# A change to a kernel

A Trainium2 kernel in Tile for eight cores. Each change is traced through the code before it is run; then its result is given, and at the end why.

## The inputs

From the reference program:

~~~python
kernel_name = 'mk_conv_attn_hybrid_d2_conv_nchw512_r4_565495'
~~~

The reference program's inputs, by name, type and shape, before any split over the cores:

~~~text
x: bfloat16 [8, 128, 16, 16]
L0_conv_wq: bfloat16 [64, 128]
L0_conv_bq: bfloat16 [64]
L0_conv_wk: bfloat16 [64, 128]
L0_conv_bk: bfloat16 [64]
L0_conv_wv: bfloat16 [128, 128]
L0_conv_wkm: bfloat16 [1, 128]
L0_conv_bkm: bfloat16 [1]
L0_conv_gamma: bfloat16 [1]
L1_attn_q_w: bfloat16 [128, 128]
L1_attn_q_b: bfloat16 [128]
L1_attn_k_w: bfloat16 [128, 128]
L1_attn_k_b: bfloat16 [128]
L1_attn_v_w: bfloat16 [128, 128]
L1_attn_v_b: bfloat16 [128]
L1_attn_out_w: bfloat16 [128, 128]
L1_attn_out_b: bfloat16 [128]
L1_ffn_router_w: bfloat16 [128, 8]
L1_ffn_w1: bfloat16 [8, 128, 256]
L1_ffn_w2: bfloat16 [8, 256, 128]
L1_ffn_w3: bfloat16 [8, 128, 256]
~~~

## The kernel

This version passes the check below.

~~~python
import math
from concourse import bass, mybir
from concourse.libnrt import (
    PhysicalAddress,
    get_dma_mask_from_physical,
    logical_to_physical_core_id,
)
BF = mybir.dt.bfloat16
F32 = mybir.dt.float32
ALU = mybir.AluOpType
ACT = mybir.ActivationFunctionType
AX = mybir.AxisListType
ENG = mybir.EngineType
ORDER = """
xo0@D mtmm@P+11 xtr0@P mt@D umm@P xte0@D gmm0@P u@D gamc@D g0@A wvtr@P+2 sim0@P wvT@A nmax0@D vm00@P+2 xo1@D
vm10@P exp0@A gmm1@P+2 vm01@P ve10@A g1@D ptr0@P+2 rs0@D sim1@P+1 ve00@A pte0@D nmax1@D ve01@A av0@P+3 vm11@P
exp1@A x10@D xtr1@P awtr@P+1 xte1@D ve11@A bn0@D ptr1@P rs1@D ag0@D awT@A pte1@D pw0@G av1@P+2 x11@D xn0@D
tbl@A bn1@D ltr0@P+3 ag1@D lte0@D pw1@G qkv0@P+3 q0@D k0@A xn1@D v0@A prB0@D ltr1@P+4 lte1@D den0@P sB0@P
rdm0@D qkv1@P rdr0@D TB0@D q1@A rx0@G k1@A rbm0@P prA1@D v1@A num0@P prB1@G rbe0@D sA1@P att0@D TA1@D ao0@P+1
den1@P+2 x20@D sB1@P rdm1@D bm0@D ym0@P+1 rdr1@D ah0@D TB1@D rx1@G pv0@G rbm1@P+2 num1@P rbe1@D yn0@D att1@D
ytr0@P ao1@P xt0@A xf0@A x21@D gp20@P lg0@P bm1@D gp30@P sg20@A m80@D gp00@P+1 ah1@D nb0@D pv1@G sg30@A mk0@D
gp10@P+1 th0@A sg00@A cm0@D yn1@D cbA0@P+2 sg10@A ytr1@P cbB0@P xsA0@D xf1@A xt1@A lg1@P csB0@A gp11@P m81@D
up10@P nb1@D sg11@A xsB0@G up00@P mk1@D hb10@D th1@A gp01@P cm1@D hb00@D dn10@P sg01@A up30@P cbB1@P hb30@D
up20@P csB1@A dn00@P hb20@D cbA1@P dn30@P gp31@P xsA1@D dn20@P sg31@A gp21@P xsB1@D up01@P fi0@D sg21@A up11@P
hb01@D ym1@P up21@P hb11@D dn01@P up31@P hb21@D dn11@P hb31@D dn21@P dn31@P fi1@A
"""
def input_shard_spec():
    return {}
def kernel(tc, ins, outs):
    nc = tc.nc
    out = outs[0]
    x = ins["x"].rearrange("b c h w -> c b (h w)")
    with (
        tc.tile_pool(name="const", bufs=1) as cp,
        tc.tile_pool(name="work", bufs=1) as wp,
        tc.tile_pool(name="psa", bufs=2, space=bass.MemoryType.PSUM) as pa_,
        tc.tile_pool(name="psb", bufs=2, space=bass.MemoryType.PSUM) as pb_,
        tc.tile_pool(name="psm", bufs=3, space=bass.MemoryType.PSUM) as pm,
        tc.tile_pool(name="psy", bufs=1, space=bass.MemoryType.PSUM) as py,
    ):
        t = {}
        b = {}
        warm = [0]
        def bank(name, tag, dt=F32):
            pool, g = {"c0": (pa_, "c0"), "c1": (pb_, "c1"), "m": (pm, "m"), "y": (py, "y")}[tag]
            tl = pool.tile([128, 512 if dt == F32 else 1024], dt, tag=g, name=g)
            b[name] = tl
            for _ in range(warm[0]):
                dst = tl[:, 0:256] if dt == F32 else tl[:].bitcast(F32)[:, 0:256]
                nc.tensor.matmul(dst, lhsT=t["zero"][:, 0:128], rhs=t["zero"][:], start=True, stop=True)
            return tl
        def wt(shape, dt, name):
            t[name] = wp.tile(shape, dt, name=name)
            return t[name]
        def load(eng, name, shape, src, dt=BF):
            t[name] = cp.tile(shape, dt, name=name)
            eng.dma_start(out=t[name][:], in_=src)
            return t[name]
        pid = nc.vector.partition_id()
        xh = [cp.tile([128, 4, 256], BF, name=f"xh{i}") for i in range(2)]
        w_aps = {n: ins[f"L1_ffn_{n}"] for n in ("w1", "w2", "w3")}
        zero = t["zero"] = cp.tile([128, 256], BF, name="zero")
        ident = cp.tile([128, 128], BF, name="ident")
        identh = cp.tile([128, 128], BF, name="identh")
        identf = cp.tile([128, 128], F32, name="identf")
        blk = cp.tile([128, 128], BF, name="blk")
        wd = cp.tile([128, 8, 128], BF, name="wd")
        b3 = blk[:].rearrange("p (h d) -> p h d", d=16)
        ones = cp.tile([1, 128], BF, name="ones")
        mhalf = cp.tile([128, 1], F32, name="mhalf")
        eps5 = cp.tile([128, 1], F32, name="eps5")
        kpad = cp.tile([128, 352], BF, name="kpad")
        vpad = cp.tile([128, 352], BF, name="vpad")
        every = [cp.tile([128, 8, 128], BF, name=f"every{i}") for i in range(2)]
        abf = cp.tile([128, 3], F32, name="abf")
        rwf = cp.tile([128, 8], F32, name="rwf")
        aw, ab = {}, {}
        with tc.manual_schedule():
            nc.sync.dma_start(out=xh[0][:], in_=x[:, 0:4, :])
            wq = load(nc.gpsimd, "wq", [64, 128], ins["L0_conv_wq"][:, :])
            wk = load(nc.scalar, "wk", [64, 128], ins["L0_conv_wk"][:, :])
            wkm = load(nc.sync, "wkm", [128, 1], ins["L0_conv_wkm"].rearrange("o c -> c o"))
            bq = load(nc.sync, "bq", [64, 1], ins["L0_conv_bq"].rearrange("(p o) -> p o", o=1))
            gam = load(nc.scalar, "gam", [128, 1], ins["L0_conv_gamma"][:].partition_broadcast(128))
            wv = load(nc.sync, "wv", [128, 128], ins["L0_conv_wv"][:, :])
            nc.sync.dma_start(out=xh[1][:], in_=x[:, 4:8, :])
            nc.scalar.preload_act_table_set("exp_and_others")
            nc.vector.memset(ident[:], 1.0)
            nc.vector.memset(zero[:], 0.0)
            nc.vector.memset(blk[:], 1.0)
            nc.gpsimd.affine_select(out=ident[:], in_=ident[:], compare_op=ALU.is_equal, fill=0.0,
                                    base=0, pattern=[[-1, 128]], channel_multiplier=1)
            nc.gpsimd.affine_select(out=b3, in_=b3, compare_op=ALU.is_ge, fill=0.0, base=0,
                                    pattern=[[-16, 8], [0, 16]], channel_multiplier=1)
            nc.gpsimd.affine_select(out=b3, in_=b3, compare_op=ALU.is_ge, fill=0.0, base=15,
                                    pattern=[[16, 8], [0, 16]], channel_multiplier=-1)
            nc.vector.memset(ones[:], 1.0)
            nc.vector.memset(mhalf[:], -0.5)
            nc.vector.memset(eps5[:], 1e-5)
            nc.vector.memset(kpad[:, 0:96], 0.0)
            nc.vector.memset(vpad[:, 0:96], 0.0)
            nc.vector.tensor_copy(identf[:], ident[:])
            nc.vector.tensor_scalar_mul(identh[:], ident[:], 0.5)
            for d in range(8):
                nc.vector.tensor_scalar_mul(wd[:, d, :], blk[:], math.cos(math.pi / 16 * d))
            for n in ("q", "k", "v", "out"):
                aw[n] = load(nc.sync, f"{n}_w", [128, 128], ins[f"L1_attn_{n}_w"][:, :])
            for n in ("q", "k", "v"):
                ab[n] = load(nc.gpsimd, f"{n}_b", [128, 1], ins[f"L1_attn_{n}_b"].rearrange("(p o) -> p o", o=1))
            ob = load(nc.gpsimd, "out_b", [1, 128], ins["L1_attn_out_b"].rearrange("(o p) -> o p", o=1))
            rw = load(nc.sync, "rw", [128, 8], ins["L1_ffn_router_w"][:, :])
            w1 = load(nc.sync, "w1", [128, 8, 256], w_aps["w1"].rearrange("e d f -> d e f"))
            w3 = load(nc.sync, "w3", [128, 8, 256], w_aps["w3"].rearrange("e d f -> d e f"))
            w2 = load(nc.sync, "w2", [128, 8, 2, 128], w_aps["w2"].rearrange("e (p j) d -> p e j d", j=2))
            for i in range(2):
                nc.gpsimd.memset(every[i][:], 0.0)
            for i, n in enumerate(("q", "k", "v")):
                nc.gpsimd.tensor_copy(abf[:, i:i + 1], ab[n][:])
            nc.gpsimd.tensor_copy(rwf[:], rw[:])
            with tc.collective(replica_groups=[list(range(8))], shared_outs=[every[0][:], every[1][:]], sems=2) as cc:
                def cpy(e, dst, src):
                    if e == "A":
                        nc.scalar.copy(dst, src)
                    elif e == "D":
                        nc.vector.tensor_copy(dst, src)
                    else:
                        nc.gpsimd.tensor_copy(dst, src)
                def addb(e, dst, src, bias, relu=False):
                    if e == "A":
                        nc.scalar.activation(dst, src, ACT.Relu if relu else ACT.Identity, bias=bias)
                    elif relu:
                        nc.vector.tensor_scalar(dst, src, bias, 0.0, ALU.add, ALU.max)
                    else:
                        nc.vector.tensor_scalar_add(dst, src, bias)
                S = {}
                def step(fn):
                    S[fn.__name__] = fn
                    return fn
                mm = nc.tensor.matmul
                tr = nc.tensor.transpose
                vec = nc.vector
                def win(tl, r0, n):
                    a = tl[:, 32 * r0:32 * r0 + 128]
                    return bass.AP(a.tensor, a.offset, [a.ap[0], [32, n], [1, 128]])
                @step
                def mtmm(e):
                    ps = bank("mt", "m")
                    mm(ps[:, 0:128], lhsT=wq[:], rhs=wk[:], start=True, stop=True)
                @step
                def umm(e):
                    mm(bank("u", "c1")[:, 0:1], lhsT=wk[:], rhs=bq[:], start=True, stop=True)
                @step
                def gamc(e):
                    cpy(e, wt([128, 1], F32, "gamf")[:], gam[:])
                @step
                def mt(e):
                    vec.tensor_scalar_mul(wt([128, 128], BF, "mt")[:], b["mt"][:, 0:128], 0.125)
                @step
                def u(e):
                    vec.scalar_tensor_tensor(wt([128, 1], F32, "u")[:], b["u"][:, 0:1], 0.125, wkm[:], ALU.mult, ALU.add)
                @step
                def wvtr(e):
                    tr(bank("wv", "m", BF)[:, 0:128], wv[:], ident[:])
                @step
                def wvT(e):
                    nc.scalar.activation(wt([128, 128], BF, "wvT")[:], b["wv"][:, 0:128], ACT.Copy, scale=t["gamf"][:])
                @step
                def awtr(e):
                    ps = bank("aw", "m", BF)
                    for i, n in enumerate(("q", "k", "v", "out")):
                        tr(ps[:, i * 128:(i + 1) * 128], aw[n][:], ident[:])
                @step
                def awT(e):
                    cpy(e, wt([128, 4, 128], BF, "awT")[:].rearrange("p a b -> p (a b)"), b["aw"][:, 0:512])
                @step
                def tbl(e):
                    nc.scalar.activation(wt([128, 1], F32, "dummy")[:], t["x11"][:, 0:1], ACT.Silu)
                @step
                def xo(e, h):
                    vec.tensor_copy(wt([128, 4, 32], BF, f"xo{h}")[:], xh[h][:, :, bass.ds(pid * 32, 32)])
                def xof(h):
                    return t[f"xo{h}"][:].rearrange("p b m -> p (b m)")
                @step
                def gmm(e, h):
                    mm(bank(f"g{h}", f"c{h}")[:, 0:128], lhsT=t["mt"][:], rhs=xof(h), start=True, stop=True)
                @step
                def g(e, h):
                    addb(e, wt([128, 128], BF, f"g{h}")[:], b[f"g{h}"][:, 0:128], t["u"][:])
                @step
                def sim(e, h):
                    ps = bank(f"sim{h}", f"c{h}")
                    for j in range(4):
                        mm(ps[32 * j:32 * j + 32, 0:256], lhsT=t[f"g{h}"][:, j * 32:(j + 1) * 32], rhs=xh[h][:, j, :],
                           start=True, stop=True)
                @step
                def nmax(e, h):
                    vec.tensor_reduce(wt([128, 1], F32, f"nmax{h}")[:], b[f"sim{h}"][:, 0:256], axis=AX.X, op=ALU.max, negate=True)
                @step
                def exp(e, h):
                    nc.scalar.activation(wt([128, 256], BF, f"P{h}")[:], b[f"sim{h}"][:, 0:256], ACT.Exp, bias=t[f"nmax{h}"][:],
                                         accum_out=wt([128, 1], F32, f"ssum{h}")[:])
                @step
                def rs(e, h):
                    vec.reciprocal(wt([128, 1], F32, f"rs{h}")[:], t[f"ssum{h}"][:])
                def vmm(p, h):
                    ps = bank(f"v{p}{h}", "m")
                    for i in range(4):
                        j, hh = divmod(p * 4 + i, 2)
                        mm(ps[:, i * 128:(i + 1) * 128], lhsT=xh[h][:, j, hh * 128:(hh + 1) * 128], rhs=t["wvT"][:],
                           start=True, stop=True)
                def vev(e, p, h):
                    cpy(e, wt([128, 4, 128], BF, f"vT{p}{h}")[:].rearrange("p a o -> p (a o)"), b[f"v{p}{h}"][:])
                S["vm0"] = lambda e, h: vmm(0, h)
                S["vm1"] = lambda e, h: vmm(1, h)
                S["ve0"] = lambda e, h: vev(e, 0, h)
                S["ve1"] = lambda e, h: vev(e, 1, h)
                @step
                def xtr(e, h):
                    tr(bank(f"xt{h}", "m", BF)[:, 0:128], xof(h), ident[:])
                @step
                def xte(e, h):
                    cpy(e, wt([128, 128], BF, f"xT{h}")[:], b[f"xt{h}"][:, 0:128])
                @step
                def ptr(e, h):
                    ps = bank(f"pt{h}", f"c{h}", BF)
                    for i in range(2):
                        tr(ps[:, i * 128:(i + 1) * 128], t[f"P{h}"][:, i * 128:(i + 1) * 128], ident[:])
                @step
                def pte(e, h):
                    cpy(e, wt([128, 2, 128], BF, f"PT{h}")[:].rearrange("p a b -> p (a b)"), b[f"pt{h}"][:, 0:256])
                @step
                def av(e, h):
                    ps = bank(f"av{h}", f"c{h}")
                    for j in range(4):
                        for i in range(2):
                            mm(ps[32 * j:32 * j + 32, 0:128], lhsT=t[f"PT{h}"][:, i, 32 * j:32 * j + 32],
                               rhs=t[f"vT{j // 2}{h}"][:, 2 * (j % 2) + i, :], start=(i == 0), stop=(i == 1))
                @step
                def x1(e, h):
                    vec.scalar_tensor_tensor(wt([128, 128], F32, f"x1{h}")[:], b[f"av{h}"][:, 0:128], t[f"rs{h}"][:], t[f"xT{h}"][:],
                                             ALU.mult, ALU.add)
                def bn(src, tag):
                    vec.bn_stats(wt([128, 6], F32, f"st{tag}")[:], src)
                def ag(tag):
                    vec.bn_aggr(wt([128, 2], F32, f"mv{tag}")[:], t[f"st{tag}"][:])
                def pw(tag):
                    ve = wt([128, 1], F32, f"ve{tag}")
                    nc.gpsimd.tensor_tensor(ve[:], t[f"mv{tag}"][:, 1:2], eps5[:], ALU.add)
                    nc.gpsimd.tensor_tensor(wt([128, 1], F32, f"rstd{tag}")[:], ve[:], mhalf[:], ALU.pow)
                def norm(dst, src, tag):
                    vec.tensor_scalar(dst, src, t[f"mv{tag}"][:, 0:1], t[f"rstd{tag}"][:], ALU.subtract, ALU.mult)
                S["bn"] = lambda e, h: bn(t[f"x1{h}"][:], f"a{h}")
                S["ag"] = lambda e, h: ag(f"a{h}")
                S["pw"] = lambda e, h: pw(f"a{h}")
                S["xn"] = lambda e, h: norm(wt([128, 128], BF, f"xn{h}")[:], t[f"x1{h}"][:], f"a{h}")
                S["bm"] = lambda e, h: bn(t[f"x2{h}"][:], f"b{h}")
                S["ah"] = lambda e, h: ag(f"b{h}")
                S["pv"] = lambda e, h: pw(f"b{h}")
                S["yn"] = lambda e, h: norm(wt([128, 128], F32, f"yn{h}")[:], t[f"x2{h}"][:], f"b{h}")
                @step
                def ltr(e, h):
                    tr(bank(f"l{h}", f"c{h}", BF)[:, 0:128], t[f"xn{h}"][:], ident[:])
                @step
                def lte(e, h):
                    cpy(e, wt([128, 128], BF, f"lT{h}")[:], b[f"l{h}"][:, 0:128])
                @step
                def qkv(e, h):
                    ps = bank(f"qkv{h}", f"c{h}")
                    for i in range(3):
                        mm(ps[:, i * 128:(i + 1) * 128], lhsT=t["awT"][:, i, :], rhs=t[f"lT{h}"][:], start=True, stop=True)
                @step
                def q(e, h):
                    addb(e, wt([128, 128], BF, f"q{h}")[:], b[f"qkv{h}"][:, 0:128], abf[:, 0:1], relu=True)
                @step
                def k(e, h):
                    addb(e, kpad[:, 96 + 128 * h:224 + 128 * h], b[f"qkv{h}"][:, 128:256], abf[:, 1:2], relu=True)
                @step
                def v(e, h):
                    addb(e, vpad[:, 96 + 128 * h:224 + 128 * h], b[f"qkv{h}"][:, 256:384], abf[:, 2:3])
                def first(grp, h):
                    return 4 if grp == "B" and h == 1 else 0
                def groups(h):
                    return "B" if h == 0 else "AB"
                def pr(e, grp, h):
                    dst = wt([128, 4, 128], BF, f"pr{grp}{h}")
                    qb = t[f"q{h}"][:].unsqueeze(1).to_broadcast([128, 4, 128])
                    (vec if e == "D" else nc.gpsimd).tensor_tensor(dst[:], qb, win(kpad, first(grp, h), 4), ALU.mult)
                def dist(grp, i):
                    return (7 if grp == "A" else 3) - i
                def smm(grp, h):
                    ps = bank(f"s{grp}{h}", f"c{h}")
                    for i in range(4):
                        mm(ps[:, i * 128:(i + 1) * 128], lhsT=wd[:, dist(grp, i), :], rhs=t[f"pr{grp}{h}"][:, i, :],
                           start=True, stop=True)
                def tmul(grp, h):
                    vec.tensor_tensor(wt([128, 4, 128], BF, f"T{grp}{h}")[:], b[f"s{grp}{h}"][:].rearrange("p (a c) -> p a c", c=128),
                                      win(vpad, first(grp, h), 4), ALU.mult)
                for grp in "AB":
                    S["pr" + grp] = lambda e, h, grp=grp: pr(e, grp, h)
                    S["s" + grp] = lambda e, h, grp=grp: smm(grp, h)
                    S["T" + grp] = lambda e, h, grp=grp: tmul(grp, h)
                @step
                def den(e, h):
                    ps = bank(f"den{h}", f"c{h}")
                    todo = [(grp, i) for grp in groups(h) for i in range(4)]
                    for n, (grp, i) in enumerate(todo):
                        mm(ps[:, 0:8], lhsT=t[f"pr{grp}{h}"][:, i, :], rhs=wd[:, dist(grp, i), ::16],
                           start=(n == 0), stop=(n == len(todo) - 1))
                @step
                def rdm(e, h):
                    vec.tensor_scalar_max(wt([128, 8], F32, f"dm{h}")[:], b[f"den{h}"][:, 0:8], 1e-6)
                @step
                def rdr(e, h):
                    vec.reciprocal(wt([128, 8], F32, f"rd{h}")[:], t[f"dm{h}"][:])
                @step
                def rx(e, h):
                    nc.gpsimd.tensor_copy(wt([128, 128], F32, f"rx{h}")[:].rearrange("p (a c) -> p a c", c=16),
                                          t[f"rd{h}"][:].unsqueeze(2).to_broadcast([128, 8, 16]))
                @step
                def rbm(e, h):
                    mm(bank(f"rb{h}", f"c{h}")[:, 0:128], lhsT=t[f"rx{h}"][:], rhs=identf[:], start=True, stop=True)
                @step
                def rbe(e, h):
                    cpy(e, wt([128, 128], F32, f"rb{h}")[:], b[f"rb{h}"][:, 0:128])
                @step
                def num(e, h):
                    ps = bank(f"num{h}", f"c{h}")
                    todo = [(grp, i) for grp in groups(h)[::-1] for i in range(4)]
                    if h == 1:
                        todo = [(grp, i) for grp in NUM_ORDER for i in range(4)]
                    for n, (grp, i) in enumerate(todo):
                        mm(ps[:, 0:128], lhsT=ident[:], rhs=t[f"T{grp}{h}"][:, i, :], start=(n == 0), stop=(n == len(todo) - 1))
                @step
                def att(e, h):
                    vec.tensor_tensor(wt([128, 128], BF, f"att{h}")[:], b[f"num{h}"][:, 0:128], t[f"rb{h}"][:], ALU.mult)
                @step
                def ao(e, h):
                    ps = bank(f"ao{h}", f"c{h}")
                    mm(ps[:, 0:128], lhsT=ones[:], rhs=ob[:], start=True, stop=False)
                    mm(ps[:, 0:128], lhsT=t[f"att{h}"][:], rhs=t["awT"][:, 3, :], start=False, stop=True)
                @step
                def x2(e, h):
                    vec.tensor_tensor(wt([128, 128], F32, f"x2{h}")[:], b[f"ao{h}"][:, 0:128], t[f"x1{h}"][:], ALU.add)
                @step
                def ytr(e, h):
                    tr(bank(f"yt{h}", f"c{h}")[:, 0:128], t[f"yn{h}"][:], identf[:])
                @step
                def xt(e, h):
                    cpy(e, wt([128, 128], BF, f"x2T{h}")[:], b[f"yt{h}"][:, 0:128])
                @step
                def xf(e, h):
                    cpy(e, wt([128, 128], F32, f"x2Tf{h}")[:], b[f"yt{h}"][:, 0:128])
                @step
                def lg(e, h):
                    mm(bank(f"lg{h}", f"c{h}")[:, 0:8], lhsT=t[f"x2Tf{h}"][:], rhs=rwf[:], start=True, stop=True)
                @step
                def m8(e, h):
                    vec.max(wt([128, 8], F32, f"m8{h}")[:], b[f"lg{h}"][:, 0:8])
                @step
                def nb(e, h):
                    m = t[f"m8{h}"]
                    vec.tensor_scalar(wt([128, 1], F32, f"nb{h}")[:], m[:, 0:1], m[:, 1:2], -0.5, ALU.add, ALU.mult)
                @step
                def th(e, h):
                    nc.scalar.activation(wt([128, 8], F32, f"th{h}")[:], b[f"lg{h}"][:, 0:8], ACT.Tanh, bias=t[f"nb{h}"][:])
                @step
                def mk(e, h):
                    vec.tensor_scalar(wt([128, 8], F32, f"mk{h}")[:], b[f"lg{h}"][:, 0:8], t[f"m8{h}"][:, 1:2], None, ALU.is_ge)
                @step
                def cm(e, h):
                    vec.scalar_tensor_tensor(wt([128, 8], BF, f"cm{h}")[:], t[f"th{h}"][:], 1.0, t[f"mk{h}"][:], ALU.add, ALU.mult)
                def cbm(grp, h):
                    ps = bank(f"cb{grp}{h}", "m")
                    for i in range(4):
                        n = "AB".index(grp) * 4 + i
                        mm(ps[:, i * 128:(i + 1) * 128], lhsT=t[f"cm{h}"][:, n:n + 1].to_broadcast([128, 128]), rhs=identh[:],
                           start=True, stop=True)
                def xs(e, h, grp, src):
                    x2b = t[f"x2T{h}"][:].unsqueeze(1).to_broadcast([128, 4, 128])
                    (vec if e == "D" else nc.gpsimd).tensor_tensor(wt([128, 4, 128], BF, f"xs{grp}{h}")[:], src, x2b, ALU.mult)
                S["cbA"] = lambda e, h: cbm("A", h)
                S["cbB"] = lambda e, h: cbm("B", h)
                S["xsA"] = lambda e, h: xs(e, h, "A", b[f"cbA{h}"][:].rearrange("p (a c) -> p a c", c=128))
                S["csB"] = lambda e, h: cpy(e, wt([128, 4, 128], BF, f"csB{h}")[:].rearrange("p a c -> p (a c)"), b[f"cbB{h}"][:])
                S["xsB"] = lambda e, h: xs(e, h, "B", t[f"csB{h}"][:])
                def gp(p, h):
                    ps = bank(f"gp{p}{h}", "m")
                    for i in range(2):
                        for j in range(2):
                            mm(ps[:, (2 * i + j) * 128:(2 * i + j + 1) * 128], lhsT=w1[:, 2 * p + i, j::2], rhs=t[f"x2T{h}"][:],
                               start=True, stop=True)
                def sg(p, h):
                    nc.scalar.activation(wt([128, 512], BF, f"sg{p}{h}")[:], b[f"gp{p}{h}"][:], ACT.Silu)
                def up(p, h):
                    ps = bank(f"up{p}{h}", "m")
                    for i in range(2):
                        for j in range(2):
                            n = 2 * p + i
                            mm(ps[:, (2 * i + j) * 128:(2 * i + j + 1) * 128], lhsT=w3[:, n, j::2],
                               rhs=t[f"xs{'AB'[n // 4]}{h}"][:, n % 4, :], start=True, stop=True)
                def hb(p, h):
                    vec.tensor_tensor(wt([128, 512], BF, f"hb{p}{h}")[:], b[f"up{p}{h}"][:], t[f"sg{p}{h}"][:], ALU.mult)
                left = {0: 4, 1: 4}
                def dn(p, h):
                    left[h] -= 1
                    for i in range(2):
                        for j in range(2):
                            mm(b[f"y{h}"][:, 0:128], lhsT=w2[:, 2 * p + i, j, :],
                               rhs=t[f"hb{p}{h}"][:, (2 * i + j) * 128:(2 * i + j + 1) * 128],
                               start=False, stop=(left[h] == 0 and i == 1 and j == 1))
                for p in range(4):
                    S[f"gp{p}"] = lambda e, h, p=p: gp(p, h)
                    S[f"sg{p}"] = lambda e, h, p=p: sg(p, h)
                    S[f"up{p}"] = lambda e, h, p=p: up(p, h)
                    S[f"hb{p}"] = lambda e, h, p=p: hb(p, h)
                    S[f"dn{p}"] = lambda e, h, p=p: dn(p, h)
                @step
                def ym(e, h):
                    mm(bank(f"y{h}", "y")[:, 0:128], lhsT=t[f"x2{h}"][:], rhs=identf[:], start=True, stop=False)
                @step
                def fi(e, h):
                    cpy(e, wt([128, 128], BF, f"mine{h}")[:], b[f"y{h}"][:, 0:128])
                    if h == 0:
                        gather(0)
                        store(0, [(nc.gpsimd, nc.sync)])
                def gather(h):
                    recv = cc.sems[h]
                    for arm in tc.SwitchCoreId([ENG.Pool]):
                        rank = arm.logical % 8
                        base = arm.logical - rank
                        def phys(r):
                            return logical_to_physical_core_id(base + r, arm.node_id_4)
                        if rank == 0:
                            cc.wait_entry_barrier(synchronizes=[every[h][:]])
                            n = sum(bin(get_dma_mask_from_physical(phys(r), phys(0))).count("1") for r in range(1, 8))
                            cc.wait_inc(recv, n, acquire=[every[h][:]])
                        else:
                            pa = PhysicalAddress.from_phys(phys(0), node_id=arm.node_id_4)
                            cc.remote_dma(every[h][:, rank, :], t[f"mine{h}"][:], remote_sem=recv, pid=pa.pnc, routing_id=pa.rid,
                                          dma_engine_mask=get_dma_mask_from_physical(arm.pa.phys, pa.phys))
                od = out.rearrange("b c h w -> c b (h w)")
                def store(h, engs):
                    fin = wt([128, 4, 256], BF, f"fin{h}")
                    f4 = fin[:].rearrange("p b (r m) -> p b r m", r=8)
                    nc.gpsimd.tensor_copy(f4[:, :, 0, :], t[f"mine{h}"][:].rearrange("p (b m) -> p b m", b=4))
                    ev = every[h][:].rearrange("p r (b m) -> p b r m", b=4)
                    n = len(engs)
                    for i, (ce, de) in enumerate(engs):
                        sl = slice(i * 4 // n, (i + 1) * 4 // n)
                        for bb in range(sl.start, sl.stop):
                            cpf = ce.copy if ce is nc.scalar else ce.tensor_copy
                            cpf(f4[:, bb, 1:8, :], ev[:, bb, 1:8, :])
                        de.dma_start(out=od[:, 4 * h + sl.start:4 * h + sl.stop, :], in_=fin[:, sl, :])
                steps = []
                for tok in ORDER.split():
                    name, _, w = tok.partition("+")
                    name, _, e = name.partition("@")
                    steps.append((name, e, int(w or 0)))
                seq = [name for name, _, _ in steps]
                NUM_ORDER = sorted("AB", key=lambda grp: seq.index(f"T{grp}1"))
                for name, e, w in steps:
                    warm[0] = w
                    if name in S:
                        S[name](e)
                    else:
                        S[name[:-1]](e, int(name[-1]))
                gather(1)
                store(1, [(nc.vector, nc.sync), (nc.scalar, nc.scalar)])
~~~

## The check

Each version is built for the chip and then run in the instruction-level simulator with its race detector on. The run must end, and the outputs must be finite and agree with the reference within bounds. A version can fail by a data race, a semaphore race, a deadlock, NaN or inf, wrong values, a read of memory that it has not written, or a refusal by the build. The simulator fills memory that was never written with NaN and refuses most reads of bytes that still belong to an earlier tile. Tile gives a tile its slot at its first write; tiles of one tag take their slots in the order in which the code first writes them, while other ready work may be reordered; a deadlock over slots is found when the kernel is built. The race detector takes semaphore waits and drains, with what follows from them, as order. Queue order serves between TensorE's matmuls and transposes, except in the row-tile case below; on another engine it does not order a compute instruction's write after an earlier compute instruction's read, whatever the distance. It also counts as data races, when nothing orders them, two engines on one PSUM bank and 32-partition quadrant, reads included; two matmuls from different row tiles of one tiling mode into one bank and quadrant; and two Pool instructions in which different Q7 cores both read or both write the same 16 partitions, the cores being counted from each operand's start partition. A wait on an engine's compute instruction covers its earlier compute instructions. Most reads of SBUF or PSUM bytes last written under another tensor's name are refused, padding included.

## Change 1, to the kernel above

~~~diff
--- before.py
+++ after.py
@@ -12,17 +12,18 @@
 AX = mybir.AxisListType
 ENG = mybir.EngineType
 ORDER = """
-xo0@D mtmm@P+11 xtr0@P mt@D umm@P xte0@D gmm0@P u@D gamc@D g0@A wvtr@P+2 sim0@P wvT@A nmax0@D vm00@P+2 xo1@D
-vm10@P exp0@A gmm1@P+2 vm01@P ve10@A g1@D ptr0@P+2 rs0@D sim1@P+1 ve00@A pte0@D nmax1@D ve01@A av0@P+3 vm11@P
-exp1@A x10@D xtr1@P awtr@P+1 xte1@D ve11@A bn0@D ptr1@P rs1@D ag0@D awT@A pte1@D pw0@G av1@P+2 x11@D xn0@D
-tbl@A bn1@D ltr0@P+3 ag1@D lte0@D pw1@G qkv0@P+3 q0@D k0@A xn1@D v0@A prB0@D ltr1@P+4 lte1@D den0@P sB0@P
-rdm0@D qkv1@P rdr0@D TB0@D q1@A rx0@G k1@A rbm0@P prA1@D v1@A num0@P prB1@G rbe0@D sA1@P att0@D TA1@D ao0@P+1
-den1@P+2 x20@D sB1@P rdm1@D bm0@D ym0@P+1 rdr1@D ah0@D TB1@D rx1@G pv0@G rbm1@P+2 num1@P rbe1@D yn0@D att1@D
-ytr0@P ao1@P xt0@A xf0@A x21@D gp20@P lg0@P bm1@D gp30@P sg20@A m80@D gp00@P+1 ah1@D nb0@D pv1@G sg30@A mk0@D
-gp10@P+1 th0@A sg00@A cm0@D yn1@D cbA0@P+2 sg10@A ytr1@P cbB0@P xsA0@D xf1@A xt1@A lg1@P csB0@A gp11@P m81@D
-up10@P nb1@D sg11@A xsB0@G up00@P mk1@D hb10@D th1@A gp01@P cm1@D hb00@D dn10@P sg01@A up30@P cbB1@P hb30@D
-up20@P csB1@A dn00@P hb20@D cbA1@P dn30@P gp31@P xsA1@D dn20@P sg31@A gp21@P xsB1@D up01@P fi0@D sg21@A up11@P
-hb01@D ym1@P up21@P hb11@D dn01@P up31@P hb21@D dn11@P hb31@D dn21@P dn31@P fi1@A
+xo0@D mtmm@P+11 umm@P xtr0@P mt@D u@D xte0@D gmm0@P gamc@D g0@A wvtr@P+2 sim0@P wvT@A nmax0@D vm10@P+2 xo1@D
+vm00@P exp0@A gmm1@P+1 vm11@P ve10@A g1@D ptr0@P+1 rs0@D sim1@P+1 ve00@A vm01@P+1 nmax1@D pte0@A ve01@D
+xtr1@P+3 exp1@A av0@P ve11@A xte1@D x10@D ptr1@P+1 rs1@D pte1@A bn0@D awtr@P ag0@D av1@P awT@A x11@D pw0@G
+tbl@A bn1@D ag1@D xn0@D pw1@G ltr0@P+8 lte0@D xn1@D qkv0@P+2 ltr1@P q0@D k0@A v0@A lte1@D prB0@D qkv1@P den0@P
+q1@D k1@A sB0@P v1@A rdm0@D prA1@D eB0@A rdr0@D prB1@D sA1@P rx0@G TB0@D den1@P eA1@A rbm0@P rdm1@D num0@P
+rdr1@D rbe0@A TA1@G sB1@P att0@D TB1@D ao0@P x20@D rx1@G num1@P+1 bm0@D rbm1@P ah0@D pv0@G ym0@P+2 rbe1@D
+att1@D yn0@D ao1@P x21@D ytr0@P xf0@D xt0@A bm1@D gp30@P+2 ah1@D lg0@P gp20@P pv1@G sg30@A m80@D gp00@P nb0@D
+sg20@A mk0@D gp10@P yn1@D th0@A sg00@A ytr1@P+2 cm0@D cbB0@P xf1@D sg10@A cbA0@P xt1@D xsB0@D lg1@P csA0@A
+gp21@P m81@D sg21@A gp01@P nb1@D xsA0@G mk1@D up30@P sg01@A up20@P+1 hb30@D th1@A gp11@P ue20@A cm1@D dn30@P
+sg11@A cbB1@P hb20@D up00@P csB1@A up10@P hb00@D dn20@P ue10@A cbA1@P xsB1@D gp31@P csA1@A hb10@D dn00@P up21@P
+sg31@A xsA1@D up31@P dn10@P ue21@A hb31@D up11@P fi0@A up01@P hb21@G hb11@D ym1@P dn31@P hb01@D dn11@P dn21@P
+dn01@P fi1@A
 """
 def input_shard_spec():
     return {}
@@ -71,7 +72,7 @@
         eps5 = cp.tile([128, 1], F32, name="eps5")
         kpad = cp.tile([128, 352], BF, name="kpad")
         vpad = cp.tile([128, 352], BF, name="vpad")
-        every = [cp.tile([128, 8, 128], BF, name=f"every{i}") for i in range(2)]
+        fin = [cp.tile([128, 4, 256], BF, name=f"fin{i}") for i in range(2)]
         abf = cp.tile([128, 3], F32, name="abf")
         rwf = cp.tile([128, 8], F32, name="rwf")
         aw, ab = {}, {}
@@ -79,11 +80,11 @@
             nc.sync.dma_start(out=xh[0][:], in_=x[:, 0:4, :])
             wq = load(nc.gpsimd, "wq", [64, 128], ins["L0_conv_wq"][:, :])
             wk = load(nc.scalar, "wk", [64, 128], ins["L0_conv_wk"][:, :])
-            wkm = load(nc.sync, "wkm", [128, 1], ins["L0_conv_wkm"].rearrange("o c -> c o"))
-            bq = load(nc.sync, "bq", [64, 1], ins["L0_conv_bq"].rearrange("(p o) -> p o", o=1))
-            gam = load(nc.scalar, "gam", [128, 1], ins["L0_conv_gamma"][:].partition_broadcast(128))
+            nc.sync.dma_start(out=xh[1][:], in_=x[:, 4:8, :])
+            bq = load(nc.scalar, "bq", [64, 1], ins["L0_conv_bq"].rearrange("(p o) -> p o", o=1))
+            wkm = load(nc.scalar, "wkm", [128, 1], ins["L0_conv_wkm"].rearrange("o c -> c o"))
             wv = load(nc.sync, "wv", [128, 128], ins["L0_conv_wv"][:, :])
-            nc.sync.dma_start(out=xh[1][:], in_=x[:, 4:8, :])
+            gam = load(nc.sync, "gam", [128, 1], ins["L0_conv_gamma"][:].partition_broadcast(128))
             nc.scalar.preload_act_table_set("exp_and_others")
             nc.vector.memset(ident[:], 1.0)
             nc.vector.memset(zero[:], 0.0)
@@ -101,8 +102,6 @@
             nc.vector.memset(vpad[:, 0:96], 0.0)
             nc.vector.tensor_copy(identf[:], ident[:])
             nc.vector.tensor_scalar_mul(identh[:], ident[:], 0.5)
-            for d in range(8):
-                nc.vector.tensor_scalar_mul(wd[:, d, :], blk[:], math.cos(math.pi / 16 * d))
             for n in ("q", "k", "v", "out"):
                 aw[n] = load(nc.sync, f"{n}_w", [128, 128], ins[f"L1_attn_{n}_w"][:, :])
             for n in ("q", "k", "v"):
@@ -113,11 +112,13 @@
             w3 = load(nc.sync, "w3", [128, 8, 256], w_aps["w3"].rearrange("e d f -> d e f"))
             w2 = load(nc.sync, "w2", [128, 8, 2, 128], w_aps["w2"].rearrange("e (p j) d -> p e j d", j=2))
             for i in range(2):
-                nc.gpsimd.memset(every[i][:], 0.0)
+                nc.gpsimd.memset(fin[i][:], 0.0)
             for i, n in enumerate(("q", "k", "v")):
                 nc.gpsimd.tensor_copy(abf[:, i:i + 1], ab[n][:])
             nc.gpsimd.tensor_copy(rwf[:], rw[:])
-            with tc.collective(replica_groups=[list(range(8))], shared_outs=[every[0][:], every[1][:]], sems=2) as cc:
+            for d in range(8):
+                nc.gpsimd.tensor_scalar(wd[:, d, :], blk[:], math.cos(math.pi / 16 * d), 1.0, ALU.mult, ALU.mult)
+            with tc.collective(replica_groups=[list(range(8))], shared_outs=[fin[0][:], fin[1][:]], sems=2) as cc:
                 def cpy(e, dst, src):
                     if e == "A":
                         nc.scalar.copy(dst, src)
@@ -292,13 +293,19 @@
                     for i in range(4):
                         mm(ps[:, i * 128:(i + 1) * 128], lhsT=wd[:, dist(grp, i), :], rhs=t[f"pr{grp}{h}"][:, i, :],
                            start=True, stop=True)
-                def tmul(grp, h):
-                    vec.tensor_tensor(wt([128, 4, 128], BF, f"T{grp}{h}")[:], b[f"s{grp}{h}"][:].rearrange("p (a c) -> p a c", c=128),
+                def src4(name, h, ps):
+                    tl = t.get(f"{name}{h}")
+                    return tl[:] if tl is not None else b[ps][:].rearrange("p (a c) -> p a c", c=128)
+                def ev4(e, name, h, ps):
+                    cpy(e, wt([128, 4, 128], BF, f"{name}{h}")[:].rearrange("p a c -> p (a c)"), b[ps][:])
+                def tmul(e, grp, h):
+                    (vec if e == "D" else nc.gpsimd).tensor_tensor(wt([128, 4, 128], BF, f"T{grp}{h}")[:], src4(f"e{grp}", h, f"s{grp}{h}"),
                                       win(vpad, first(grp, h), 4), ALU.mult)
                 for grp in "AB":
                     S["pr" + grp] = lambda e, h, grp=grp: pr(e, grp, h)
                     S["s" + grp] = lambda e, h, grp=grp: smm(grp, h)
-                    S["T" + grp] = lambda e, h, grp=grp: tmul(grp, h)
+                    S["T" + grp] = lambda e, h, grp=grp: tmul(e, grp, h)
+                    S["e" + grp] = lambda e, h, grp=grp: ev4(e, f"e{grp}", h, f"s{grp}{h}")
                 @step
                 def den(e, h):
                     ps = bank(f"den{h}", f"c{h}")
@@ -380,9 +387,9 @@
                     (vec if e == "D" else nc.gpsimd).tensor_tensor(wt([128, 4, 128], BF, f"xs{grp}{h}")[:], src, x2b, ALU.mult)
                 S["cbA"] = lambda e, h: cbm("A", h)
                 S["cbB"] = lambda e, h: cbm("B", h)
-                S["xsA"] = lambda e, h: xs(e, h, "A", b[f"cbA{h}"][:].rearrange("p (a c) -> p a c", c=128))
-                S["csB"] = lambda e, h: cpy(e, wt([128, 4, 128], BF, f"csB{h}")[:].rearrange("p a c -> p (a c)"), b[f"cbB{h}"][:])
-                S["xsB"] = lambda e, h: xs(e, h, "B", t[f"csB{h}"][:])
+                for grp in "AB":
+                    S["cs" + grp] = lambda e, h, grp=grp: ev4(e, f"cs{grp}", h, f"cb{grp}{h}")
+                    S["xs" + grp] = lambda e, h, grp=grp: xs(e, h, grp, src4(f"cs{grp}", h, f"cb{grp}{h}"))
                 def gp(p, h):
                     ps = bank(f"gp{p}{h}", "m")
                     for i in range(2):
@@ -398,8 +405,10 @@
                             n = 2 * p + i
                             mm(ps[:, (2 * i + j) * 128:(2 * i + j + 1) * 128], lhsT=w3[:, n, j::2],
                                rhs=t[f"xs{'AB'[n // 4]}{h}"][:, n % 4, :], start=True, stop=True)
-                def hb(p, h):
-                    vec.tensor_tensor(wt([128, 512], BF, f"hb{p}{h}")[:], b[f"up{p}{h}"][:], t[f"sg{p}{h}"][:], ALU.mult)
+                def hb(e, p, h):
+                    sg4 = t[f"sg{p}{h}"][:].rearrange("p (a c) -> p a c", c=128)
+                    dst = wt([128, 512], BF, f"hb{p}{h}")[:].rearrange("p (a c) -> p a c", c=128)
+                    (vec if e == "D" else nc.gpsimd).tensor_tensor(dst, src4(f"ue{p}", h, f"up{p}{h}"), sg4, ALU.mult)
                 left = {0: 4, 1: 4}
                 def dn(p, h):
                     left[h] -= 1
@@ -412,7 +421,8 @@
                     S[f"gp{p}"] = lambda e, h, p=p: gp(p, h)
                     S[f"sg{p}"] = lambda e, h, p=p: sg(p, h)
                     S[f"up{p}"] = lambda e, h, p=p: up(p, h)
-                    S[f"hb{p}"] = lambda e, h, p=p: hb(p, h)
+                    S[f"hb{p}"] = lambda e, h, p=p: hb(e, p, h)
+                    S[f"ue{p}"] = lambda e, h, p=p: ev4(e, f"ue{p}", h, f"up{p}{h}")
                     S[f"dn{p}"] = lambda e, h, p=p: dn(p, h)
                 @step
                 def ym(e, h):
@@ -422,7 +432,7 @@
                     cpy(e, wt([128, 128], BF, f"mine{h}")[:], b[f"y{h}"][:, 0:128])
                     if h == 0:
                         gather(0)
-                        store(0, [(nc.gpsimd, nc.sync)])
+                        store(0)
                 def gather(h):
                     recv = cc.sems[h]
                     for arm in tc.SwitchCoreId([ENG.Pool]):
@@ -430,27 +440,17 @@
                         base = arm.logical - rank
                         def phys(r):
                             return logical_to_physical_core_id(base + r, arm.node_id_4)
+                        pa = PhysicalAddress.from_phys(phys(0), node_id=arm.node_id_4)
+                        cc.remote_dma(fin[h][:].rearrange("p b (r m) -> p b r m", r=8)[:, :, rank, :],
+                                      t[f"mine{h}"][:].rearrange("p (b m) -> p b m", b=4), remote_sem=recv,
+                                      pid=pa.pnc, routing_id=pa.rid,
+                                      dma_engine_mask=get_dma_mask_from_physical(arm.pa.phys, pa.phys))
                         if rank == 0:
-                            cc.wait_entry_barrier(synchronizes=[every[h][:]])
-                            n = sum(bin(get_dma_mask_from_physical(phys(r), phys(0))).count("1") for r in range(1, 8))
-                            cc.wait_inc(recv, n, acquire=[every[h][:]])
-                        else:
-                            pa = PhysicalAddress.from_phys(phys(0), node_id=arm.node_id_4)
-                            cc.remote_dma(every[h][:, rank, :], t[f"mine{h}"][:], remote_sem=recv, pid=pa.pnc, routing_id=pa.rid,
-                                          dma_engine_mask=get_dma_mask_from_physical(arm.pa.phys, pa.phys))
+                            n = sum(bin(get_dma_mask_from_physical(phys(r), phys(0))).count("1") for r in range(8))
+                            cc.wait_inc(recv, n, acquire=[fin[h][:]])
                 od = out.rearrange("b c h w -> c b (h w)")
-                def store(h, engs):
-                    fin = wt([128, 4, 256], BF, f"fin{h}")
-                    f4 = fin[:].rearrange("p b (r m) -> p b r m", r=8)
-                    nc.gpsimd.tensor_copy(f4[:, :, 0, :], t[f"mine{h}"][:].rearrange("p (b m) -> p b m", b=4))
-                    ev = every[h][:].rearrange("p r (b m) -> p b r m", b=4)
-                    n = len(engs)
-                    for i, (ce, de) in enumerate(engs):
-                        sl = slice(i * 4 // n, (i + 1) * 4 // n)
-                        for bb in range(sl.start, sl.stop):
-                            cpf = ce.copy if ce is nc.scalar else ce.tensor_copy
-                            cpf(f4[:, bb, 1:8, :], ev[:, bb, 1:8, :])
-                        de.dma_start(out=od[:, 4 * h + sl.start:4 * h + sl.stop, :], in_=fin[:, sl, :])
+                def store(h):
+                    nc.sync.dma_start(out=od[:, 4 * h:4 * h + 4, :], in_=fin[h][:])
                 steps = []
                 for tok in ORDER.split():
                     name, _, w = tok.partition("+")
@@ -465,4 +465,4 @@
                     else:
                         S[name[:-1]](e, int(name[-1]))
                 gather(1)
-                store(1, [(nc.vector, nc.sync), (nc.scalar, nc.scalar)])
+                store(1)
~~~

### Trace

1. The diff, in order.
   - `ORDER` is rewritten: new tokens `eB0`, `eA1`, `csA0`, `csA1`, `ue20`, `ue10`, `ue21`; `csB0` goes. This moves PSUM tags `c0`, `c1` (2 slots each), `m` (3) and `y` (1).
   - `every` (2 × 2048 B) is replaced by `fin` (2 × 2048 B) in `const`.
   - Loads of `bq`, `wkm`, `gam` and `xh[1]` change queue or place.
   - The `wd` fill moves from VectorE to GpSimd; the memsets and `shared_outs` now name `fin`.
   - `src4`, `ev4`, `tmul(e,...)`, `xs` and `hb(e,...)` get optional SBUF staging.
   - `gather`: every rank sends, rank 0 included; `wait_entry_barrier` goes; the count runs over `range(8)`.
   - `store`: one DMA from `fin[h]`; the local copies go.

2. Slots of `c0`: it is enough that every reader of the tile two back comes before the new tile. The order is g0, sim0, pt0, av0, l0, qkv0, den0, sB0, rb0, num0, ao0, yt0, lg0.
   - First trips: `ptr0` needs `g0@A`, earlier; `av0` needs `nmax0` and `exp0`, both earlier.
   - Middle: `sB0` needs `q0 k0 v0`, earlier; `rbm0` needs `rdm0`; `num0` needs the reader of sB0, now only `eB0@A`, earlier.
   - Last: `ao0` needs `rbe0`, `ytr0` needs `att0`, `lg0` needs `x20`. All precede.

3. Slots of `c1`: u, g1, sim1, pt1, av1, l1, qkv1, sA1, den1, sB1, num1, rb1, ao1, yt1, lg1. `sim1` needs `u@D`, `ptr1` needs `g1`, and `av1` needs `exp1`. `sA1` needs `lte1`; `den1` needs `q1@D k1@A v1@A`, all on the fifth line ahead of it. `sB1` needs `eA1@A`, `num1` needs `rdm1`, `rbm1` needs `TB1@D`, `ao1` needs `att1`, `ytr1` needs `rbe1`, `lg1` needs `x21`. Each is earlier, so no wait points forward.

4. Slots of `m`, three back: mt, xt0, wv, v10, v00, v11, v01, xt1, aw, gp30, gp20, gp00, gp10, cbB0, cbA0, gp21, gp01, up30, up20, gp11, cbB1, up00, up10, cbA1, gp31, up21, up31, up11, up01.
   - `vm01` needs `ve10`; `xtr1` needs `ve00`; `awtr` needs `ve11`; `gp30` needs `ve01@D`.
   - `gp10` needs `sg30`; `cbB0` needs `sg20`; `cbA0` needs `sg00`; `gp21` needs `sg10`; `gp01` needs `xsB0@D`; `up30` needs `csA0@A`.
   - `up20` needs `sg21`; `gp11` needs `sg01`; `cbB1` needs `hb30`; `up00` needs `ue20`; `up10` needs `sg11`; `cbA1` needs `csB1`.
   - `gp31` needs `hb00`; `up21` needs `ue10`; `up31` needs `csA1`; `up11` needs `sg31`; `up01` needs `ue21`.
   Every one is earlier. Tag `y`: `ym1` follows `fi0@A`. The slots form no cycle.

5. Is any tile read before its step? `num0` follows `TB0`, which follows `eB0` and `v0`. `num1` follows `TA1` and `TB1`, and `NUM_ORDER` becomes A, B. `up30`/`up20` follow `xsB0`; `up00`/`up10` follow `xsA0@G`; `up21`/`up31` follow `xsB1`; `up11`/`up01` follow `xsA1`. `fi0` comes after `dn30 dn20 dn00 dn10`, `fi1` after `dn31 dn11 dn21 dn01`; `left[h]` reaches 0 on the fourth call each time. `xn1` follows `pw1`, and `yn1` follows `pv1`. All present.

6. Does GpSimd touch PSUM? The Trainium skill's PSUM page forbids it. `TA1@G`: `src4("eA", 1, ...)` finds `t["eA1"]`. `xsA0@G`: finds `csA0`. `hb21@G`: key `ue2`+`1` is `ue21`, written before. `pw`, `rx` and `prB1` use SBUF only. Keys absent, such as `ue30`, fall to PSUM only under `@D`. VectorE gets one PSUM input in each case.

7. `hb` shapes: [128,4,128] for source, `sg4` and `dst`; `dn` still slices the flat [128,512] tile at `(2 * i + j) * 128`. The layout agrees.

8. `wd` on GpSimd: `nc.gpsimd.tensor_scalar(wd[:, d, :], blk[:], cos, 1.0, mult, mult)`, SBUF to SBUF with all operands at partition 0, so each Q7 core keeps its own 16 partitions. Its result is blk × cos × 1, as before. `sB0` and `den0` read it through tracked dependencies.

9. Bank sharing: `xf0@D` and `xt0@A` now read yt0 from two engines. Colliding reads would be an error, but Tile serialises same-bank pairs of two engines within a tensor. `q0@D`/`k0@A` on qkv0 fall under the same tracking.

10. Removed blocks in `store`: the `mine` copy into r = 0 and the seven-rank copies. Who writes r = 0 now? Rank 0 itself, by `cc.remote_dma(fin[h]...[:, :, rank, :], mine...)` with rank 0. Source and destination are both [128,4,32]; column is b*256 + rank*32 + m, matching `pid * 32` in `xo`.

11. Count: each sender uses mask(phys(r), phys(0)); `n` sums the same masks over r = 0..7. All eight senders are needed to reach `n`, `recv` differs for h = 0 and 1, and `acquire=[fin[h][:]]` precedes `store(h)`. No subset of increments meets it.

12. Is a peer's write ordered after rank 0's `memset(fin[i])` without `wait_entry_barrier`? `fin` is in `shared_outs`, and the memsets precede the collective. Peers wait for a collective's ready signals. In the earlier text rank 0 sent nothing, so it alone called the barrier; now it makes a `remote_dma` like the peers, which never called the barrier explicitly. Whether that call takes the barrier inside is in lines not printed; nothing printed shows it missing.

13. Does Pool blocking in `gather(0)` hang? `hb21@G` queues behind rank 0's wait for `mine0` of all ranks. Peers' `mine0` needs nothing from rank 0 after entry, and each sender proceeds to its own `hb21` afterwards. No cycle.

14. Small runs: 64 B segments are below the 512 B at which the skill's DMA page speaks of read-modify-write; the earlier 256 B runs were below it too, but that alone does not settle adjacent segments. The segments are disjoint bytes, so no access overlaps in the detector's sense.

15. Other ranks' outputs become zeros where earlier they held their own block in slot 0 and zeros elsewhere. Neither was the full result, so rank 0's output carries the comparison. Their `fin` is fully written by the memset, so nothing unwritten is stored.

16. Space: seven new 1 KiB staging tiles less `csB0`, with two 2 KiB buffers removed; growth is small.

17. Weighing: slots, dataflow, engines and counts close. The riskiest new access is rank 0's self-directed `remote_dma` with the explicit barrier gone; it is closed by `shared_outs=[fin[0][:], fin[1][:]]` and by `n` over `range(8)` with `acquire`. The forecast is a pass, with the remaining doubt in the collective's unseen handling of a self send.

Verdict before the run: it passes the check (chance of passing: 80 in 100).

### Result

The version was refused by the build.

~~~text
AssertionError: expected contiguous dims after the partition dim: ap=[[1024, 128], [256, 4], [1, 32]]
~~~

## Trying a fix

The build refuses one access pattern here: its dimensions after the partition do not form one run. Row step 1024 is the 4 * 256 elements of `fin`; `[256, 4], [1, 32]` is `[:, :, rank, :]` of its `p b r m` view: four runs of 32 elements, 256 apart. `mine` has rows of 128, so the message belongs to the destination of `cc.remote_dma`, which the change moved from `every[h][:, rank, :]`, one run of 128, to this view. Step 10 compared shapes and columns but not contiguity. A repair can give every sender one run per partition in a shared buffer. Making `fin` rank-major, `[128, 8, 128]`, does so with one send per core, so the count stays right. The reorder to image-major then belongs in `store`, where plain DMAs, one per image, read `[128, 8, 32]`. Four smaller sends per core would instead need a fourfold count. No other remote destination is printed.

~~~diff
--- before.py
+++ after.py
@@ -73,5 +73,5 @@
         kpad = cp.tile([128, 352], BF, name="kpad")
         vpad = cp.tile([128, 352], BF, name="vpad")
-        fin = [cp.tile([128, 4, 256], BF, name=f"fin{i}") for i in range(2)]
+        fin = [cp.tile([128, 8, 128], BF, name=f"fin{i}") for i in range(2)]
         abf = cp.tile([128, 3], F32, name="abf")
         rwf = cp.tile([128, 8], F32, name="rwf")
@@ -442,6 +442,5 @@
                             return logical_to_physical_core_id(base + r, arm.node_id_4)
                         pa = PhysicalAddress.from_phys(phys(0), node_id=arm.node_id_4)
-                        cc.remote_dma(fin[h][:].rearrange("p b (r m) -> p b r m", r=8)[:, :, rank, :],
-                                      t[f"mine{h}"][:].rearrange("p (b m) -> p b m", b=4), remote_sem=recv,
+                        cc.remote_dma(fin[h][:, rank, :], t[f"mine{h}"][:], remote_sem=recv,
                                       pid=pa.pnc, routing_id=pa.rid,
                                       dma_engine_mask=get_dma_mask_from_physical(arm.pa.phys, pa.phys))
@@ -451,5 +450,7 @@
                 od = out.rearrange("b c h w -> c b (h w)")
                 def store(h):
-                    nc.sync.dma_start(out=od[:, 4 * h:4 * h + 4, :], in_=fin[h][:])
+                    ev = fin[h][:].rearrange("p r (b m) -> p b r m", b=4)
+                    for bb in range(4):
+                        nc.sync.dma_start(out=od[:, 4 * h + bb, :].rearrange("c (r m) -> c r m", r=8), in_=ev[:, bb, :, :])
                 steps = []
                 for tok in ORDER.split():
~~~

The destination becomes one run of 128 elements, the form that the passing kernel used, and the semaphore count and buffer size do not change. The stores stay within three dimensions and write disjoint bytes; each reads `fin[h]`, so each waits for the count in `acquire`. What remains is what the refusal may have hidden: rank 0 sending to itself without `wait_entry_barrier`, and the rewritten order. A pass is the likelier outcome. Chance of passing: 74 in 100.

The patched version passed the check.

The run confirms the refused operand, and that the self send without `wait_entry_barrier` and the new order pass; it was not run on a chip. The patch cures the fault. It gives up each half's single store for four of 64-byte runs; one local reorder before one store would also serve. Excluding `mine` does not alone settle the operand: the read in `xo` has the same steps, but is unchanged.

## Why change 1 failed

The rule is the message's own: the dims after the partition dim must form one run; it names no call, and the passing run bears out that the remote destination is meant. Before the change `every[h][:, rank, :]` was 128 adjacent elements per partition, and the gaps arose only in the local copies into `f4`. Those copies, and the strided read in `xo`, are not held to the rule.

On a chip. The build refuses this version, so no program exists and nothing reaches a chip.

The trace in hindsight. Step 10 took equal shapes and the right column as enough; its own "b*256 + rank*32 + m" holds the gap, and it never asked whether the remote call accepts one. Step 14 saw the "64 B segments" too, but used them for size and overlap only.

Step 13 is false where it has `hb21@G` queue behind rank 0's wait: `cc.wait_inc` by default executes nothing and holds no engine; later uses of the `acquire=` buffers wait. Step 6 lists `prB1` among the GpSimd work, but the new `ORDER` has `prB1@D`.

Step 12's doubt, and step 17's about the self send, came out well: the patched version keeps the self send, calls no `cc.wait_entry_barrier` and passes. Step 17 looked for the risk there instead of in the operand's layout.

To carry over. When a change sends a remote DMA straight into its final strided place instead of a staging tile, write out the destination's access pattern and check that the dims after the partition dim form one contiguous run; matching shapes do not show it. The source was one run in every version here, so these runs do not show whether it is held to the same rule.
